# A change to a kernel

A Trainium2 kernel in raw Bass. Each change is traced through the code before it is run; then its result is given, and at the end why.

## The inputs

From the reference program:

~~~python
kernel_name = 'mk_adaln_d1_jaxref_r8_268de6'
~~~

The reference program's inputs, by name, type and shape:

~~~text
L0_attn_x: float32 [4, 512, 128]
L0_attn_norm_w: float32 [128]
L0_attn_in_w: float32 [512, 128]
L0_attn_in_b: float32 [512]
L0_attn_dwa_k: float32 [256, 1, 4]
L0_attn_dwa_b: float32 [256]
L0_attn_A: float32 [256, 16]
L0_attn_Bm: float32 [16, 256]
L0_attn_sym_k: float32 [256, 1, 9]
L0_attn_sym_b: float32 [256]
L0_attn_pw_w: float32 [256, 256]
L0_attn_pw_b: float32 [256]
L0_attn_ha_w: float32 [128, 256]
L0_attn_ha_b: float32 [128]
L0_attn_hb_w: float32 [128, 256]
L0_attn_hb_b: float32 [128]
L0_attn_fuse_w: float32 [256, 256]
L0_attn_fuse_b: float32 [256]
L0_attn_out_w: float32 [128, 256]
L0_attn_out_b: float32 [128]
L0_ffn_router_w: float32 [160, 128]
L0_ffn_expert_bias: float32 [160]
L0_ffn_w_gate: float32 [160, 64, 128]
L0_ffn_w_down: float32 [160, 128, 64]
L0_ffn_w_gate_shared: float32 [64, 128]
L0_ffn_w_down_shared: float32 [128, 64]
L0_c: float32 [4, 128]
L0_wmod: float32 [128, 768]
~~~

## The kernel

This version passes the check below. Parts that the changes do not touch are left out, as marked.

~~~python
from contextlib import ExitStack
import concourse.bass as bass
from concourse import mybir
F32 = mybir.dt.float32
F16 = mybir.dt.float16
BF16 = mybir.dt.bfloat16
ALU = mybir.AluOpType
ACT = mybir.ActivationFunctionType
AX = mybir.AxisListType
P = 128
B, L, D = 4, 512, 128
DI = 2 * D
ML = DI // P
DS, DC = 16, 4
KS = 2 * DC + 1
PADL = KS // 2
NT = L // P
E, TOPK, INTER = 160, 8, 64
ROUTED_SCALE = 2.5
BLOCKS = E // 2
BODY = 8
BODIES = BLOCKS // BODY
GROUPS = BLOCKS // 4
LAG = BODY - 1
URING = 4
OWN_DVE = (3, 7)
SLOTS = (BLOCKS - BODY) // 2
SLOTB = 2
CSLOTS = 4
LOADS = BLOCKS // SLOTB
WS = 16.0
ES_SCALE = 64.0
PIECE = 8
NPIECE = BLOCKS // PIECE
STAGING = 3
HI_LAG = 2
PIECE_AT = (2, 2, 3, 4, 5, 9, 16, 17, 17, 18, 18, 19, 20, 21, 21, 21, 25, 26, 28, 28)
PIECE_DVE = (0, 1, 3, 7, 9, 11, 13, 15, 17, 18)
V = {}
_at = 0
for _n, _w in (("norm_w", 1), ("in_b", 4), ("dwa_b", ML), ("sym_b", ML), ("pw_b", ML), ("fuse_b", ML),
               ("ha_b", 1), ("hb_b", 1), ("dwa_k", ML * DC), ("sym_k", ML * KS), ("A", ML * DS), ("BmT", ML * DS),
               ("cT", B)):
    V[_n] = (_at, _w)
    _at += _w
NV = _at
M = {}
_at = 0
for _n, _w in (("wmod", 6 * D), ("in_wT", 2 * DI), ("inv", ML * D), ("haT", ML * P), ("hbT", ML * P),
               ("pw", ML * DI), ("fuseT", ML * DI), ("outT", ML * D), ("rT", E), ("sgT", INTER)):
    M[_n] = (_at, _w)
    _at += _w
NM = _at
def build(nc, x, vecs, mats, sdT, rows, idf_c, wg, wd, out):
    c_dram = nc.dram_tensor("combine", (B, E, L), F32, kind="Internal").ap()
    with ExitStack() as ctx:
        def sb(name, shape, dt=F32):
            return ctx.enter_context(nc.sbuf_tensor(name, shape, dt))
        def sem(name):
            return ctx.enter_context(nc.semaphore(name))
        bank = [ctx.enter_context(nc.psum_tensor(f"bank{i}", [P, 512], F32)) for i in range(8)]
        up_ps, acc_ps = bank[0:URING], bank[4]
        pa, pb, pc = bank[5], bank[6], bank[7]
        vec = sb("vec", [P, NV])
        mat = sb("mat", [P, NM])
        idf = sb("idf", [P, P])
        room = [0]
        def over_mat(shape, dt=F32):
            words = shape[0] * shape[1] * (2 if dt == F16 else 4) // 4
            ap = mat[:, room[0]:room[0] + words]
            room[0] += words
            assert room[0] <= NM
            ap = ap if dt == F32 else ap.bitcast(dt)
            return ap.rearrange("p (a b) -> p a b", a=shape[0])
        sdf = sb("sdf", [INTER, P])
        brow = sb("brow", [P, E + D])
        def v(name, i=0, n=1):
            at = V[name][0] + i
            return vec[:, at:at + n]
        def m(name, i=0, n=None):
            at, w = M[name]
            return mat[:, at + i:at + (w if n is None else i + n)]
# ... lines 83 to 90 left out
        sd_h, sd_l = sb("sd_h", [INTER, P], F16), sb("sd_l", [INTER, P], F16)
        cbr = sb("cbr", [P, CSLOTS, SLOTB * L])
        jb, bz, by = sb("jb", [P, 1]), sb("bz", [P, 1]), sb("by", [P, ML])
        sct = sb("sct", [P, B])
        mod = sb("mod", [P, B, 6 * D])
        wg_h, wg_l = sb("wg_h", [P, BLOCKS * P], F16), sb("wg_l", [P, BLOCKS * P], F16)
        wd_h, wd_l = sb("wd_h", [P, BLOCKS * P], F16), sb("wd_l", [P, BLOCKS * P], F16)
        xt, h, x2, xf, ot, t1, hn = (sb(n, [P, NT, D]) for n in ("xt", "h", "x2", "xf", "ot", "t1", "hn"))
        base = xt
        hb, t2, h2 = (over_mat([NT, D]) for _ in range(3))
        xc2, t3 = t1, t2
        st, mv, st2, mv2 = sb("st", [P, NT, 6]), sb("mv", [P, NT, 2]), sb("st2", [P, NT, 6]), sb("mv2", [P, NT, 2])
        ve, rstd, ms, mse, rms, ve2, rstd2 = (sb(n, [P, NT]) for n in ("ve", "rstd", "ms", "mse", "rms", "ve2", "rstd2"))
        mhalf, eps5, eps6 = (sb(n, [P, NT]) for n in ("mhalf", "eps5", "eps6"))
        hn_h, hn_l = sb("hn_h", [P, L], F16), sb("hn_l", [P, L], F16)
        vp = sb("vp", [P, ML, L + 2 * PADL])
        z_h, z_l = sb("z_h", [P, L], F16), sb("z_l", [P, L], F16)
        cv = sb("cv", [P, ML, L])
        sbv = cv
        s_h, s_l = over_mat([ML, L], F16), sb("s_l", [P, ML, L], F16)
        gate = sb("gate", [P, ML, L])
        gy = cv
        g_h, g_l = s_h, s_l
        h2_h, h2_l = sb("h2_h", [P, B, L], F16), sb("h2_l", [P, B, L], F16)
        def routes(t):
            return t[:].rearrange("p m l -> p (m l)")[:, 0:NT * E].rearrange("p (n e) -> p n e", n=NT)
        lg, pr, rp = routes(gate), over_mat([NT, E]), routes(cv)
        cw = lg
        mx = sb("mx", [P, NT, TOPK])
        sm, sme, rs = sb("sm", [P, NT]), sb("sme", [P, NT]), sb("rs", [P, NT])
        cT0, cT1 = (t.rearrange("p n d -> p (n d)") for t in (hb, h2))
        ss = h[0:INTER].rearrange("p n d -> p (n d)")
        ss_h, ss_l = sb("ss_h", [INTER, L], F16), sb("ss_l", [INTER, L], F16)
        gw = sb("gw", [P, BODY, L])
        gw_h, gw_l = sb("gw_h", [P, BODY, L], F16), sb("gw_l", [P, BODY, L], F16)
        accs = t1[:].rearrange("p n d -> p (n d)")
        sq = hn
        stage_sb = gw[:, 0:2 * STAGING].rearrange("p (a b) l -> p a (b l)", b=2)
        gmag, gsgn = (t.rearrange("p m (u j d) -> p (m u) j d", u=2, j=2)  for t in (gw[:, 6:8],
                                                                            cbr[:, 3].rearrange("p (m l) -> p m l", m=ML)))
        scb = gate[:, 0, :].rearrange("p (b r) -> p b r", b=B)
        wf = cbr[:, 0, 0:640]
        gmat, qmat = cbr[:, 1, 0:P], cbr[:, 1, P:P + DI]
        ak, a1, bm4 = (cbr[:, 2, i * DI:(i + 1) * DI].rearrange("p (m k) -> p m k", m=ML) for i in range(3))
        s = {n: sem(n) for n in (
            "ld_idf ld_vec ld_wmod ld_mat ld_rows ld_sd x_loaded out_stored out_free ot_set cT_stored "
            "pads mhalf_set ak_set silu_c scb_set mod_ps mod_half mod_set gmag_set gsgn_set gates_set "
            "fold1 fold1_sb fold2 fold3 win_f win_hi win_lo wz_f wz_hi wz_lo wab_f wab_hi wab_lo wo_f wo_hi wo_lo jb_set bz_set by_set "
            "piece_scaled piece_hi piece_lo piece_lo_dve "
            "stats aggr ve_set rstd_set t1_set h_set sq_set mse_set rms_set hn_set hnT hnT_hi hnT_lo "
            "val_ps z_ps gate_ps v_sb z_hi z_lo conv0 conv1 gate_sb silu_b s_hi s_lo0 s_lo1 y_ps gy_set g_hi g_lo o_ps "
            "hb_set hg_set base_set t2_set x2_set stats2 aggr2 ve2_set rstd2_set xc2_set h2_set h2T h2T_hi h2T_lo "
            "lg_ps lg_set pr_set mx_set rp_set cw_set sm_set sme_set rs_set cn_set cT cT_sb xf_set "
            "sh_up sh_silu sh_hi sh_lo up_ready silu_done gw_done hi_act hi_dve lo_pool lo_dve acc_ready acc_sb accT t3_set"
        ).split()}
        cb_landed = [sem(f"cb_landed{i}") for i in range(CSLOTS)]
        ld_piece = [sem(f"ld_piece{i}") for i in range(STAGING)]
        wpiece = [wg[:, i * PIECE * P:(i + 1) * PIECE * P] for i in range(NPIECE)] + \
                 [wd[:, i * PIECE * P:(i + 1) * PIECE * P] for i in range(NPIECE)]
        xv = x.rearrange("b (n p) d -> b p n d", p=P)
        ov = out.rearrange("b (n p) d -> b p n d", p=P)
        def bc(ap, n):
            return ap.rearrange("p (t o) -> p t o", o=1).broadcast_to([P, NT, n])
        def hid(t, c):
            return t[:, bass.ds(c, 1), :].rearrange("p a l -> p (a l)")
        def modr(c, j, k=NT):
            return mod[:, bass.ds(c, 1), j * D:(j + 1) * D].broadcast_to([P, k, D])
        def cached_wait(eng, sem_, c):
            eng.wait_ge(s["ld_vec"], 16)
            eng.wait_ge(sem_, c + 1)
        def count(c, i8, k, owned=range(BODY)):
            return c * (BODIES * len(owned)) + i8 * len(owned) + sum(j <= k for j in owned)
        OTHERS = tuple(j for j in range(BODY) if j not in OWN_DVE)
        def split_wait(eng, part, c, i8, k):
            if k in OWN_DVE:
                eng.wait_ge(s[f"{part}_dve"], count(c, i8, k, OWN_DVE))
            else:
                eng.wait_ge(s["hi_act" if part == "hi" else "lo_pool"], count(c, i8, k, OTHERS))
        def before(i8, k, n):
            return (i8, k - n) if k >= n else (i8 - 1, k - n + BODY)
        def is_first(c, i8, k, n):
            return isinstance(c, int) and c == 0 and isinstance(i8, int) and i8 * BODY + k < n
        def pieces_after(n):
            return [i for i, at in enumerate(PIECE_AT) if at == n]
        def piece_wait(eng, i):
            on_dve = sum(j <= i for j in PIECE_DVE)
            if i in PIECE_DVE:
                eng.wait_ge(s["piece_lo_dve"], on_dve)
            else:
                eng.wait_ge(s["piece_lo"], i + 1 - on_dve)
        def chunks(eng, prologue, block, stage, end, finish):
            prologue()
            for k in range(BODY):
                block(0, 0, k)
            with eng.Fori(0, B - 1) as c:
                for n in range(SLOTS):
                    block(c, 1 + n // 4, n % 4 * 2)
                    block(c, 1 + n // 4, n % 4 * 2 + 1)
                    stage(c + 1, n)
                for k in range(BODY):
                    block(c, BODIES, k)
                end(c)
            with eng.Fori(1, BODIES) as i8:
                for k in range(BODY):
                    block(B - 1, i8, k)
            finish(B - 1)
        block = ctx.enter_context(nc.Block())
        @block.sync
        def _(sp):
            sp.dma_start(vec[:], vecs).then_inc(s["ld_vec"], 16)
            sp.dma_start(xt[:], xv[0]).then_inc(s["x_loaded"], 16)
            sp.dma_start(mat[:, 0:6 * D], mats[:, 0:6 * D]).then_inc(s["ld_wmod"], 16)
            sp.dma_start(mat[:, 6 * D:], mats[:, 6 * D:]).then_inc(s["ld_mat"], 16)
            sp.dma_start(sdf[:], sdT).then_inc(s["ld_sd"], 16)
            sp.dma_start(brow[:], rows.broadcast_to([P, E + D])).then_inc(s["ld_rows"], 16)
            sp.dma_start(idf[:], idf_c).then_inc(s["ld_idf"], 16)
            for i in range(2 * NPIECE):
                if i >= STAGING:
                    piece_wait(sp, i - STAGING)
                sp.dma_start(stage_sb[:, i % STAGING, :], wpiece[i]).then_inc(ld_piece[i % STAGING], 16)
            sp.sem_inc(s["out_free"], 1)
            def load_cb(c, j4, q):
                row = c_dram[bass.ds(c, 1)].rearrange("a (g h w) t -> a g h (w t)", h=2, w=4)
                g = j4 * 2 + q // 2
                src = row[:, bass.ds(g, 1), :, q % 2 * SLOTB * L:(q % 2 + 1) * SLOTB * L]\
                    .rearrange("a g h t -> (a g) h t").broadcast_to([INTER, 2, SLOTB * L])
                sp.dma_start(cbr[:, q, :], src).then_inc(cb_landed[q], 16)
            def body_cb(c, j4):
                for q in range(CSLOTS):
                    sp.wait_ge(s["gw_done"], count(c, j4 - 1, 2 * q + 1))
                    load_cb(c, j4, q)
            def store(c):
                sp.wait_ge(s["ot_set"], c + 1)
                sp.dma_start(ov[bass.ds(c, 1)].rearrange("a p n d -> (a p) n d"), ot[:]).then_inc(s["out_stored"], 16)
# ... lines 225 to 234 left out
                body_cb(c, 1)
                store(c - 1)
                with sp.Fori(2, BODIES) as j4:
                    body_cb(c, j4)
                sp.wait_ge(s["out_stored"], c * 16)
                sp.sem_inc(s["out_free"], 1)
            store(B - 1)
            sp.wait_ge(s["out_stored"], 16 * B)
        @block.gpsimd
        def _(pool):
            g = nc.gpsimd
            for t, value in ((mhalf, -0.5), (eps5, 1e-5), (eps6, 1e-6)):
                g.memset(t[:], value).then_inc(s["mhalf_set"], 1)
            pool.wait_ge(s["mhalf_set"], 3)
            for t in (ak, a1, bm4, vp[:], z_h[:], z_l[:]):
                g.memset(t, 0.0).then_inc(s["pads"], 1)
            def piece(i):
                at = slice(i % NPIECE * PIECE * P, (i % NPIECE + 1) * PIECE * P)
                hi, lo = ((wg_h, wg_l) if i < NPIECE else (wd_h, wd_l))
                pool.wait_ge(s["piece_hi"], i + 1)
                g.tensor_tensor(lo[:, at], stage_sb[:, i % STAGING, :], hi[:, at], ALU.subtract)\
                    .then_inc(s["piece_lo"], 1)
            def stage(c, n):
                if n == 0:
                    pool.wait_ge(s["aggr"], c + 1)
                    g.tensor_tensor(ve[:], mv[:, :, 1], eps5[:], ALU.add).then_inc(s["ve_set"], 1)
                    pool.wait_ge(s["ve_set"], c + 1)
                    g.tensor_tensor(rstd[:], ve[:], mhalf[:], ALU.pow).then_inc(s["rstd_set"], 1)
                elif n == 2:
                    pool.wait_ge(s["sq_set"], c + 1)
                    g.tensor_tensor(mse[:], ms[:], eps6[:], ALU.add).then_inc(s["mse_set"], 1)
                    pool.wait_ge(s["mse_set"], c + 1)
                    g.tensor_tensor(rms[:], mse[:], mhalf[:], ALU.pow).then_inc(s["rms_set"], 1)
                elif n == 11:
                    g.tensor_tensor(hb[:], h[:], outb.rearrange("p (o d) -> p o d", o=1).broadcast_to([P, NT, D]),
                                    ALU.add).then_inc(s["hb_set"], 1)
                elif n == 13:
                    pool.wait_ge(s["s_hi"], c * ML + 1)
                    g.tensor_tensor(s_l[:, 0, :], sbv[:, 0, :], s_h[:, 0, :], ALU.subtract).then_inc(s["s_lo0"], 1)
                elif n == 19:
                    pool.wait_ge(s["gates_set"], 1)
                    pool.wait_ge(s["hb_set"], c + 1)
                    g.tensor_tensor(hb[:], hb[:], modr(c, 2), ALU.mult).then_inc(s["hg_set"], 1)
                elif n == 21:
                    pool.wait_ge(s["hg_set"], c + 1)
                    g.tensor_tensor(base[:], hb[:], xt[:], ALU.add).then_inc(s["base_set"], 1)
                elif n == 23:
                    pool.wait_ge(s["aggr2"], c + 1)
                    g.tensor_tensor(ve2[:], mv2[:, :, 1], eps5[:], ALU.add).then_inc(s["ve2_set"], 1)
                    pool.wait_ge(s["ve2_set"], c + 1)
                    g.tensor_tensor(rstd2[:], ve2[:], mhalf[:], ALU.pow).then_inc(s["rstd2_set"], 1)
            def low(c, i8, k):
                if k in OTHERS:
                    split_wait(pool, "hi", c, i8, k)
                    g.tensor_tensor(gw_l[:, k, :], gw[:, k, :], gw_h[:, k, :], ALU.subtract)\
                        .then_inc(s["lo_pool"], 1)
            def prologue():
                for n in range(SLOTS):
                    if n == 11:
                        pool.wait_ge(s["ld_rows"], 16)
                        pool.wait_ge(s["gmag_set"], 1)
                    stage(0, n)
                    for i in pieces_after(n):
                        if i not in PIECE_DVE:
                            piece(i)
            chunks(pool, prologue, low, stage, lambda c: None, lambda c: None)
        @block.scalar
        def _(act):
            a = nc.scalar.activation
            def rows_of(b):
                act.wait_ge(s["mod_ps"], 2 * b + 1)
                a(mod[:, b, 0:512], up_ps[0][:], ACT.Copy).then_inc(s["mod_half"], 1)
                act.wait_ge(s["mod_ps"], 2 * b + 2)
                a(mod[:, b, 512:768], up_ps[1][:, 0:256], ACT.Copy).then_inc(s["mod_half"], 1)
            def piece(i):
                dst = (wg_h if i < NPIECE else wd_h)[:, i % NPIECE * PIECE * P:(i % NPIECE + 1) * PIECE * P]
                src = stage_sb[:, i % STAGING]
                act.wait_ge(ld_piece[i % STAGING], 16 * (i // STAGING + 1))
                if i in PIECE_DVE:
                    a(dst, src, ACT.Copy, scale=ES_SCALE).then_inc(s["piece_hi"], 1)
                else:
                    a(src, src, ACT.Copy, scale=ES_SCALE).then_inc(s["piece_scaled"], 1)
                    act.wait_ge(s["piece_scaled"], i + 1 - sum(j <= i for j in PIECE_DVE))
                    a(dst, src, ACT.Copy).then_inc(s["piece_hi"], 1)
            def setup(n):
                if n == 0:
                    act.wait_ge(s["ld_vec"], 16)
                    a(sct[:], v("cT", 0, B), ACT.Silu).then_inc(s["silu_c"], 1)
                    rows_of(0)
                elif n == 3:
                    act.wait_ge(s["win_f"], 1)
                    a(win_h[:], wf[:, 0:2 * DI], ACT.Copy).then_inc(s["win_hi"], 1)
                elif n == 5:
                    act.wait_ge(s["wz_f"], 1)
                    a(wz_h[:], wf[:, 512:640], ACT.Copy).then_inc(s["wz_hi"], 1)
                elif n == 8:
                    rows_of(1)
                elif n == 9:
                    act.wait_ge(s["fold3"], 1)
                    a(wa_h[:], up_ps[2][:, 0:DI], ACT.Copy).then_inc(s["wab_hi"], 1)
                    act.wait_ge(s["fold3"], 2)
                    a(wb_h[:].rearrange("p m o -> p (m o)"), up_ps[3][:], ACT.Copy, scale=WS).then_inc(s["wab_hi"], 1)
                    rows_of(2)
                elif n == 10:
                    rows_of(3)
                    act.wait_ge(s["mod_half"], 2 * B)
                    a(gmag, mod[:].rearrange("p b (k j d) -> p b k j d", k=2, j=3)[:, :, :, 2, :], ACT.Abs)\
                        .then_inc(s["gmag_set"], 1)
                elif n == 17:
                    a(wo_h[:].rearrange("p m d -> p (m d)"), m("outT"), ACT.Copy, scale=WS).then_inc(s["wo_hi"], 1)
                    a(wr_h[:], m("rT"), ACT.Copy, scale=ES_SCALE).then_inc(s["wo_hi"], 1)
                    a(sg_h[:], m("sgT"), ACT.Copy, scale=ES_SCALE).then_inc(s["wo_hi"], 1)
                    act.wait_ge(s["ld_sd"], 16)
                    a(sd_h[:], sdf[:], ACT.Copy, scale=ES_SCALE).then_inc(s["wo_hi"], 1)
            def stage(c, n):
                if n == 2:
                    for t in range(NT):
                        act.wait_ge(s["h_set"], c * NT + t + 1)
                        last = a(sq[:, t, :], h[:, t, :], ACT.Square, scale=D ** -0.5, accum_out=ms[:, t:t + 1])
                    last.then_inc(s["sq_set"], 1)
                elif n == 5:
                    act.wait_ge(s["hnT"], c + 1)
                    a(hn_h[:], pa[:], ACT.Copy).then_inc(s["hnT_hi"], 1)
                elif n == 7:
                    for k in range(ML):
                        act.wait_ge(s["val_ps"], c * ML + k + 1)
                        a(vp[:, k, PADL:PADL + L], (pb, pc)[k][:], ACT.Identity, bias=v("in_b", ML + k),
                          scale=1.0 / WS).then_inc(s["v_sb"], 1)
                elif n in (8, 9):
                    act.wait_ge(s["z_ps"], c + 1)
                    for k in (2 * n - 16, 2 * n - 15):
                        lo, hi = max(0, 1 - k), min(L, L + 1 - k)
                        q = slice(32 * k, 32 * k + 32)
                        a(z_h[q, lo:hi], pa[q, lo + k - 1:hi + k - 1], ACT.Identity, bias=bz[q, 0:1])\
                            .then_inc(s["z_hi"], 1)
                elif n == 10:
                    for k in range(ML):
                        act.wait_ge(s["gate_ps"], c * ML + k + 1)
                        a(gate[:, k, :], (pb, pc)[k][:], ACT.Sigmoid, bias=v("in_b", k), scale=1.0 / WS)\
                            .then_inc(s["gate_sb"], 1)
                elif n in (12, 16):
                    k = (n - 12) // 4
                    act.wait_ge(s[f"conv{k}"], c * KS + KS)
                    a(sbv[:, k, :], cv[:, k, :], ACT.Silu).then_inc(s["silu_b"], 1)
                    act.wait_ge(s["silu_b"], c * ML + k + 1)
                    a(s_h[:, k, :], sbv[:, k, :], ACT.Copy).then_inc(s["s_hi"], 1)
                elif n == 27:
                    act.wait_ge(s["h2T"], c + 1)
                    a(hid(h2_h, c), pa[:], ACT.Copy).then_inc(s["h2T_hi"], 1)
                elif n == 29:
                    act.wait_ge(s["sh_up"], c + 1)
                    a(ss, pa[0:INTER, :], ACT.Silu, scale=1.0 / ES_SCALE).then_inc(s["sh_silu"], 1)
                    act.wait_ge(s["sh_silu"], c + 1)
                    a(ss_h[:], ss, ACT.Copy).then_inc(s["sh_hi"], 1)
                elif n == 30:
                    act.wait_ge(s["lg_set"], c * 2 + 2)
                    a(pr, lg, ACT.Sigmoid).then_inc(s["pr_set"], 1)
                elif n == 34:
                    act.wait_ge(s["cT"], c + 1)
                    a(cT0, pb[:], ACT.Copy).then_inc(s["cT_sb"], 1)
                    a(cT1[0:E - P, :], pc[0:E - P, :], ACT.Copy).then_inc(s["cT_sb"], 1)
                    act.wait_ge(s["cT_sb"], c * 2 + 2)
                    dst = c_dram[bass.ds(c, 1)].rearrange("a e t -> (a e) t")
                    act.dma_start(dst[0:P, :], cT0).then_inc(s["cT_stored"], 16)
                    act.dma_start(dst[P:E, :], cT1[0:E - P, :]).then_inc(s["cT_stored"], 16)
            def high(c, i8, k):
                if k in OTHERS:
                    act.wait_ge(s["gw_done"], count(c, i8, k))
                    a(gw_h[:, k, :], gw[:, k, :], ACT.Copy).then_inc(s["hi_act"], 1)
            def sums(c):
                act.wait_ge(s["acc_ready"], c + 1)
                a(accs, acc_ps[:], ACT.Copy, scale=1.0 / ES_SCALE).then_inc(s["acc_sb"], 1)
            def hidden(c, i8, k):
                if isinstance(i8, int) and i8 == BODIES and k == LAG - 1:
                    sums(c)
                act.wait_ge(s["up_ready"], count(c, i8, k))
                a(gw[:, k, :], up_ps[k % URING][:], ACT.Silu, scale=1.0 / ES_SCALE).then_inc(s["silu_done"], 1)
                if not is_first(c, i8, k, HI_LAG):
                    high(c, *before(i8, k, HI_LAG))
                if isinstance(i8, int) and i8 == 1 and k == 0:
                    act.wait_ge(s["x2_set"], c + 1)
                    act.dma_start(xt[:], xv[bass.ds(c + 1, 1)].rearrange("a p n d -> (a p) n d"))\
                        .then_inc(s["x_loaded"], 16)
            def prologue():
                for n in range(SLOTS):
                    setup(n)
                    stage(0, n)
                    for i in pieces_after(n):
                        piece(i)
            def finish(c):
                for k in range(BODY - HI_LAG, BODY):
                    high(c, BODIES - 1, k)
                sums(c)
            chunks(act, prologue, hidden, stage, lambda c: None, finish)
        @block.vector
        def _(dve):
            e = nc.vector
            def add_one(b):
                for j in (1, 4):
                    dve.wait_ge(s["mod_half"], 2 * b + (2 if j == 4 else 1))
                    r = mod[:, b, j * D:(j + 1) * D]
                    e.tensor_scalar(r, r, 1.0, None, ALU.add).then_inc(s["mod_set"], 1)
            def gates():
                rows25 = mod[:].rearrange("p b (k j d) -> p b k j d", k=2, j=3)[:, :, :, 2, :]
                dve.wait_ge(s["gmag_set"], 1)
                e.tensor_scalar(gsgn, rows25, 0.0, None, ALU.is_ge).then_inc(s["gsgn_set"], 1)
                dve.wait_ge(s["gsgn_set"], 1)
                e.tensor_scalar(gsgn, gsgn, 2.0, -1.0, ALU.mult, ALU.add).then_inc(s["gsgn_set"], 1)
                dve.wait_ge(s["gsgn_set"], 2)
                e.tensor_scalar(gmag, gmag, 0.25, None, ALU.max).then_inc(s["gsgn_set"], 1)
                dve.wait_ge(s["gsgn_set"], 3)
                e.tensor_tensor(rows25, gsgn, gmag, ALU.mult).then_inc(s["gates_set"], 1)
                dve.wait_ge(s["gates_set"], 1)
            def setup(n):
                if n == 0:
                    dve.wait_ge(s["silu_c"], 1)
                    e.tensor_copy(scb[:], sct[:].rearrange("p (b o) -> p b o", o=1).broadcast_to([P, B, P]))\
                        .then_inc(s["scb_set"], 1)
                    dve.wait_ge(s["ld_vec"], 16)
# ... lines 454 to 461 left out
                elif n == 1:
                    add_one(0)
                    dve.wait_ge(s["mod_set"], 2)
                elif n == 2:
                    dve.wait_ge(s["ld_mat"], 16)
                    e.tensor_scalar(wf[:, 0:2 * DI], m("in_wT"), v("norm_w"), WS, ALU.mult, ALU.mult)\
                        .then_inc(s["win_f"], 1)
                elif n == 3:
                    dve.wait_ge(s["fold1"], 1)
                    e.tensor_copy(gmat[:], pc[:, 0:P]).then_inc(s["fold1_sb"], 1)
                    e.tensor_copy(qmat[:], pc[:, P:P + DI]).then_inc(s["fold1_sb"], 1)
                    e.tensor_tensor(jb[:], pc[:, 384:385], v("hb_b"), ALU.add).then_inc(s["jb_set"], 1)
                elif n == 4:
                    dve.wait_ge(s["win_hi"], 1)
                    e.tensor_tensor(win_l[:], wf[:, 0:2 * DI], win_h[:], ALU.subtract).then_inc(s["win_lo"], 1)
                    dve.wait_ge(s["fold2"], 1)
                    e.tensor_scalar(wf[:, 512:640], acc_ps[:, 0:P], v("norm_w"), WS, ALU.mult, ALU.mult)\
                        .then_inc(s["wz_f"], 1)
                    e.tensor_scalar(bz[:], acc_ps[:, 128:129], WS, None, ALU.mult).then_inc(s["bz_set"], 1)
                elif n == 6:
                    dve.wait_ge(s["wz_hi"], 1)
                    e.tensor_tensor(wz_l[:], wf[:, 512:640], wz_h[:], ALU.subtract).then_inc(s["wz_lo"], 1)
                elif n == 13:
                    dve.wait_ge(s["wab_hi"], 1)
                    e.tensor_tensor(wa_l[:], up_ps[2][:, 0:DI], wa_h[:], ALU.subtract).then_inc(s["wab_lo"], 1)
                    dve.wait_ge(s["wab_hi"], 2)
                    e.scalar_tensor_tensor(out=wb_l[:].rearrange("p m o -> p (m o)"), in0=up_ps[3][:], scalar=WS,
                                           in1=wb_h[:].rearrange("p m o -> p (m o)"), op0=ALU.mult,
                                           op1=ALU.subtract).then_inc(s["wab_lo"], 1)
                    e.tensor_tensor(by[:], up_ps[2][:, 256:256 + ML], v("fuse_b", 0, ML), ALU.add)\
                        .then_inc(s["by_set"], 1)
                    dve.wait_ge(s["by_set"], 1)
                    e.tensor_scalar(by[:], by[:], WS, None, ALU.mult).then_inc(s["by_set"], 1)
                elif n == 19:
                    gates()
                    for i, (hi, src, lo) in enumerate(((wo_h[:].rearrange("p m d -> p (m d)"), m("outT"),
                                                        wo_l[:].rearrange("p m d -> p (m d)")),
                                                       (wr_h[:], m("rT"), wr_l[:]), (sg_h[:], m("sgT"), sg_l[:]),
                                                       (sd_h[:], sdf[:], sd_l[:]))):
                        dve.wait_ge(s["wo_hi"], i + 1)
                        e.scalar_tensor_tensor(out=lo, in0=src, scalar=WS if i == 0 else ES_SCALE, in1=hi,
                                               op0=ALU.mult, op1=ALU.subtract).then_inc(s["wo_lo"], 1)
                    dve.wait_ge(s["by_set"], 2)
                elif n == 22:
                    for b in range(1, B):
                        add_one(b)
                    dve.wait_ge(s["gates_set"], 1)
                    dve.wait_ge(s["ld_rows"], 16)
            def piece(i):
                at = slice(i % NPIECE * PIECE * P, (i % NPIECE + 1) * PIECE * P)
                hi, lo = ((wg_h, wg_l) if i < NPIECE else (wd_h, wd_l))
                dve.wait_ge(s["piece_hi"], i + 1)
                e.scalar_tensor_tensor(out=lo[:, at], in0=stage_sb[:, i % STAGING, :], scalar=ES_SCALE, in1=hi[:, at],
                                       op0=ALU.mult, op1=ALU.subtract).then_inc(s["piece_lo_dve"], 1)
            def row(c, j):
                return mod[:, bass.ds(c, 1), j * D:(j + 1) * D].rearrange("p a d -> p (a d)")
            def conv(c, mm, k):
                src = vp[:, mm, k:k + L]
                if k == 0:
                    dve.wait_ge(s["v_sb"], c * ML + mm + 1)
                    e.tensor_scalar(cv[:, mm, :], src, v("sym_k", mm * KS), v("sym_b", mm), ALU.mult, ALU.add)\
                        .then_inc(s[f"conv{mm}"], 1)
                else:
                    dve.wait_ge(s[f"conv{mm}"], c * KS + k)
                    e.scalar_tensor_tensor(out=cv[:, mm, :], in0=src, scalar=v("sym_k", mm * KS + k),
                                           in1=cv[:, mm, :], op0=ALU.mult, op1=ALU.add).then_inc(s[f"conv{mm}"], 1)
            def rests(c, *taps):
                for k in taps:
                    lo, hi = max(0, 1 - k), min(L, L + 1 - k)
                    q = slice(32 * k, 32 * k + 32)
                    dve.wait_ge(s["z_hi"], c * DC + k + 1)
                    e.scalar_tensor_tensor(out=z_l[q, lo:hi], in0=pa[q, lo + k - 1:hi + k - 1], scalar=bz[q, 0:1],
                                           in1=z_h[q, lo:hi], op0=ALU.add, op1=ALU.subtract).then_inc(s["z_lo"], 1)
            def stage(c, n):
# ... lines 536 to 570 left out
                elif n in (19, 20):
# ... lines 572 to 574 left out
                    e.scalar_tensor_tensor(out=gy[:, k, :], in0=(pb, pc)[k][:], scalar=by[:, k:k + 1],
                                           in1=gate[:, k, :], op0=ALU.add, op1=ALU.mult).then_inc(s["gy_set"], 1)
                elif n == 21:
                    dve.wait_ge(s["gy_set"], c * ML + ML)
# ... lines 579 to 622 left out
                elif n == 31:
# ... lines 624 to 626 left out
                    for t in range(NT):
                        last = e.max(mx[:, t, :], pr[:, t, :])
                    last.then_inc(s["mx_set"], 1)
                    cached_wait(dve, s["mx_set"], c)
# ... lines 631 to 645 left out
            def parts(c, i8, k):
                if k in OWN_DVE:
                    dve.wait_ge(s["gw_done"], count(c, i8, k))
                    e.tensor_copy(gw_h[:, k, :], gw[:, k, :]).then_inc(s["hi_dve"], 1)
                    split_wait(dve, "hi", c, i8, k)
                    e.tensor_tensor(gw_l[:, k, :], gw[:, k, :], gw_h[:, k, :], ALU.subtract).then_inc(s["lo_dve"], 1)
            def weigh(c, i8, k):
                dve.wait_ge(s["silu_done"], count(c, i8, k))
                dve.wait_ge(cb_landed[k // 2], c * (16 * LOADS // CSLOTS) + i8 * 16 + 16)
                e.tensor_tensor(gw[:, k, :], gw[:, k, :], cbr[:, k // 2, k % 2 * L:(k % 2 + 1) * L], ALU.mult)\
                    .then_inc(s["gw_done"], 1)
                if not is_first(c, i8, k, 1):
                    parts(c, *before(i8, k, 1))
            def prologue():
                for n in range(SLOTS):
                    setup(n)
                    stage(0, n)
                    for i in pieces_after(n):
                        if i in PIECE_DVE:
                            piece(i)
                e.tensor_copy(xf[:], x2[:]).then_inc(s["xf_set"], 1)
            def result(c):
                dve.wait_ge(s["accT"], c + 1)
                e.tensor_tensor(t3[:], pa[:].rearrange("p (n d) -> p n d", d=D), modr(c, 5), ALU.mult)\
                    .then_inc(s["t3_set"], 1)
                dve.wait_ge(s["out_free"], c + 1)
                dve.wait_ge(s["t3_set"], c + 1)
                e.tensor_tensor(ot[:], t3[:], xf[:], ALU.add).then_inc(s["ot_set"], 1)
            def end(c):
                result(c)
                dve.wait_ge(s["ot_set"], c + 1)
                e.tensor_copy(xf[:], x2[:]).then_inc(s["xf_set"], 1)
            def finish(c):
                parts(c, BODIES - 1, BODY - 1)
                result(c)
            chunks(dve, prologue, weigh, stage, end, finish)
        @block.tensor
        def _(pe):
            mm = nc.tensor.matmul
            def split(dst, lhs, rhs, start=True, stop=True):
                (lh, ll), (rh, rl) = lhs, rhs
                mm(dst, lh, rh, start=start, stop=False)
                mm(dst, ll, rh, start=False, stop=False)
                return mm(dst, lh, rl, start=False, stop=stop)
            def rows_of(b):
                if b:
                    pe.wait_ge(s["mod_half"], 2 * b)
                mm(up_ps[0][:], scb[:, b, :], m("wmod", 0, 512)).then_inc(s["mod_ps"], 1)
                mm(up_ps[1][:, 0:256], scb[:, b, :], m("wmod", 512, 256)).then_inc(s["mod_ps"], 1)
            def setup(n):
                if n == 0:
                    pe.wait_ge(s["ld_wmod"], 16)
                    pe.wait_ge(s["scb_set"], 1)
                    rows_of(0)
                    pe.wait_ge(s["ld_mat"], 16)
                    pe.wait_ge(s["ak_set"], ML * (2 * DC + 1))
                    for k in range(ML):
                        mm(pc[:, 0:P], m("haT", k * P, P), bm4[:, k, :], start=(k == 0), stop=(k == ML - 1))
                    for k in range(ML):
                        mm(pc[:, P:P + DI], m("hbT", k * P, P), m("pw", k * DI, DI), start=(k == 0),
                           stop=(k == ML - 1))
                    for k in range(ML):
                        last = mm(pc[:, 384:385], m("hbT", k * P, P), v("pw_b", k), start=(k == 0),
                                  stop=(k == ML - 1))
                    last.then_inc(s["fold1"], 1)
                    for k in range(ML):
                        mm(acc_ps[:, 0:P], m("inv", k * D, D), ak[:, k, :], start=(k == 0), stop=(k == ML - 1))
                    for k in range(ML):
                        mm(acc_ps[:, 128:129], ak[:, k, :], v("in_b", ML + k), start=(k == 0), stop=False)
                    for k in range(ML):
                        last = mm(acc_ps[:, 128:129], a1[:, k, :], v("dwa_b", k), start=False, stop=(k == ML - 1))
                    last.then_inc(s["fold2"], 1)
                    pe.wait_ge(s["ld_idf"], 16)
                elif n == 7:
                    pe.wait_ge(s["win_lo"], 1)
                    pe.wait_ge(s["wz_lo"], 1)
                elif n == 8:
                    pe.wait_ge(s["fold1_sb"], 2)
                    pe.wait_ge(s["jb_set"], 1)
                    mm(up_ps[2][:, 0:DI], gmat[:], m("fuseT", 0, DI))
                    for k in range(ML):
                        mm(up_ps[2][:, 256 + k:257 + k], m("fuseT", k * P, P), v("ha_b"), start=True, stop=False)
                        last = mm(up_ps[2][:, 256 + k:257 + k], m("fuseT", DI + k * P, P), jb[:], start=False,
                                  stop=True)
                    last.then_inc(s["fold3"], 1)
                    for k in range(ML):
                        last = mm(up_ps[3][:, k * DI:(k + 1) * DI], qmat[:, k * P:(k + 1) * P], m("fuseT", DI, DI))
                    last.then_inc(s["fold3"], 1)
                elif n == 9:
                    for b in range(1, B):
                        rows_of(b)
                elif n == 16:
                    pe.wait_ge(s["wab_lo"], 2)
                    pe.wait_ge(s["by_set"], 1)
                elif n == 22:
                    pe.wait_ge(s["wo_lo"], 4)
            hnT = (hn_h[:], hn_l[:])
            def stage(c, n):
                if n == 5:
                    pe.wait_ge(s["hn_set"], c + 1)
                    for t in range(NT):
                        last = nc.tensor.transpose(pa[:, t * P:(t + 1) * P], hn[:, t, :], idf[:])
                    last.then_inc(s["hnT"], 1)
                elif n == 7:
                    pe.wait_ge(s["hnT_lo"], c + 1)
                    for k in range(ML):
                        w = slice(DI + k * P, DI + (k + 1) * P)
                        split((pb, pc)[k][:], (win_h[:, w], win_l[:, w]), hnT).then_inc(s["val_ps"], 1)
                    split(pa[:], (wz_h[:], wz_l[:]), hnT).then_inc(s["z_ps"], 1)
                elif n == 8:
                    for k in range(ML):
                        pe.wait_ge(s["v_sb"], c * ML + k + 1)
                        w = slice(k * P, (k + 1) * P)
                        split((pb, pc)[k][:], (win_h[:, w], win_l[:, w]), hnT).then_inc(s["gate_ps"], 1)
                elif n == 16:
                    pe.wait_ge(s["gate_sb"], c * ML + ML)
                    pe.wait_ge(s["s_lo0"], c + 1)
                    for k in range(ML):
                        w = slice(k * P, (k + 1) * P)
                        split((pb, pc)[k][:], (wb_h[:, 0, w], wb_l[:, 0, w]), (s_h[:, 0, :], s_l[:, 0, :]), stop=False)
                elif n == 19:
                    pe.wait_ge(s["s_lo1"], c + 1)
                    pe.wait_ge(s["z_lo"], c * DC + DC)
                    for k in range(ML):
                        w = slice(k * P, (k + 1) * P)
                        split((pb, pc)[k][:], (wb_h[:, 1, w], wb_l[:, 1, w]), (s_h[:, 1, :], s_l[:, 1, :]),
                              start=False, stop=False)
                        split((pb, pc)[k][:], (wa_h[:, w], wa_l[:, w]), (z_h[:], z_l[:]), start=False)\
                            .then_inc(s["y_ps"], 1)
                elif n == 23:
                    pe.wait_ge(s["g_lo"], c + 1)
                    for t in range(NT):
                        q = slice(t * P, (t + 1) * P)
                        for i in range(ML):
                            last = split(pa[:, t * D:(t + 1) * D], (g_h[:, i, q], g_l[:, i, q]),
                                         (wo_h[:, i, :], wo_l[:, i, :]), start=(i == 0), stop=(i == ML - 1))
                    last.then_inc(s["o_ps"], 1)
                elif n == 27:
                    pe.wait_ge(s["h2_set"], c * NT + NT)
                    for t in range(NT):
                        last = nc.tensor.transpose(pa[:, t * P:(t + 1) * P], h2[:, t, :], idf[:])
                    last.then_inc(s["h2T"], 1)
                elif n == 29:
                    pe.wait_ge(s["h2T_lo"], c + 1)
                    for t in range(NT):
                        q = slice(t * P, (t + 1) * P)
                        last = split((pb, pc)[t // 2][:, t % 2 * E:(t % 2 + 1) * E],
                                     (hid(h2_h, c)[:, q], hid(h2_l, c)[:, q]), (wr_h[:], wr_l[:]))
                        if t % 2:
                            last.then_inc(s["lg_ps"], 1)
                    split(pa[0:INTER, :], (sg_h[:], sg_l[:]), (hid(h2_h, c), hid(h2_l, c))).then_inc(s["sh_up"], 1)
                elif n == 34:
                    pe.wait_ge(s["cn_set"], c + 1)
                    for t in range(NT):
                        nc.tensor.transpose(pb[:, t * P:(t + 1) * P], cw[:, t, 0:P], idf[:])
                        last = nc.tensor.transpose(pc[0:E - P, t * P:(t + 1) * P], cw[:, t, P:E], idf[:])
                    last.then_inc(s["cT"], 1)
            def weights(i8, k):
                return bass.ds(((i8 % BODIES if isinstance(i8, int) else i8) * BODY + k) * P, P)
            def down(c, i8, k):
                split_wait(pe, "lo", c, i8, k)
                w = weights(i8, k)
                return split(acc_ps[:], (wd_h[:, w], wd_l[:, w]), (gw_h[:, k, :], gw_l[:, k, :]), start=False,
                             stop=(k == BODY - 1 and isinstance(i8, int) and i8 == BODIES - 1))
            def products(c, i8, k):
                if not is_first(c, i8, k, URING):
                    pe.wait_ge(s["silu_done"], count(c, *before(i8, k, URING)))
                w = weights(i8, k)
                chunk = c + 1 if isinstance(i8, int) and i8 == BODIES else c
                split(up_ps[k % URING][:], (wg_h[:, w], wg_l[:, w]), (hid(h2_h, chunk), hid(h2_l, chunk)))\
                    .then_inc(s["up_ready"], 1)
                if isinstance(i8, int) and i8 % BODIES == 0 and k == LAG:
                    if i8:
                        pe.wait_ge(s["acc_sb"], c + 1)
                    pe.wait_ge(s["sh_lo"], chunk + 1)
                    split(acc_ps[:], (sd_h[:], sd_l[:]), (ss_h[:], ss_l[:]), stop=False)
                if not is_first(c, i8, k, LAG):
                    last = down(c, *before(i8, k, LAG))
                    if isinstance(i8, int) and i8 == BODIES and k == LAG - 1:
                        last.then_inc(s["acc_ready"], 1)
            def prologue():
                for n in range(SLOTS):
                    setup(n)
                    stage(0, n)
                piece_wait(pe, max(i for i in range(2 * NPIECE) if i not in PIECE_DVE))
                piece_wait(pe, max(PIECE_DVE))
            def end(c):
                for t in range(NT):
                    last = nc.tensor.transpose(pa[:, t * P:(t + 1) * P], accs[:, t * P:(t + 1) * P], idf[:])
                last.then_inc(s["accT"], 1)
            def finish(c):
                for k in range(BODY - LAG, BODY):
                    last = down(c, BODIES - 1, k)
                last.then_inc(s["acc_ready"], 1)
                pe.wait_ge(s["acc_sb"], c + 1)
                end(c)
            chunks(pe, prologue, products, stage, end, finish)
_W = "L0_attn_"
_F = "L0_ffn_"
def kernel(**inputs):
    import numpy as np
    import concourse.bacc as bacc
    from concourse.bass_utils import run_bass_kernel_spmd
    a = {k: np.asarray(t) for k, t in inputs.items()}
    def blocks(t):
        return np.concatenate(np.split(t.reshape(t.shape[0], -1), t.shape[0] // P), 1)
    w = {k[len(_W):]: t for k, t in a.items() if k.startswith(_W)}
    f = {k[len(_F):]: t for k, t in a.items() if k.startswith(_F)}
    vecs = np.concatenate([blocks(t) for t in (
        w["norm_w"], w["in_b"], w["dwa_b"], w["sym_b"], w["pw_b"], w["fuse_b"], w["ha_b"], w["hb_b"],
        w["dwa_k"], w["sym_k"], w["A"], w["Bm"].T, a["L0_c"].T)], 1)
    mats = np.concatenate([blocks(t) for t in (
        a["L0_wmod"], w["in_w"].T, w["in_w"][DI:], w["ha_w"].T, w["hb_w"].T, w["pw_w"], w["fuse_w"].T, w["out_w"].T,
        f["router_w"].T, f["w_gate_shared"].T)], 1)
    rows = np.concatenate([f["expert_bias"], w["out_b"]])[None]
    wg = f["w_gate"].reshape(GROUPS, 2, 4, INTER, D).transpose(4, 0, 2, 3, 1).reshape(D, BLOCKS * P)
    wd = f["w_down"].reshape(GROUPS, 2, 4, D, INTER).transpose(4, 1, 0, 2, 3).reshape(P, BLOCKS * D)
    arrays = {"x": w["x"], "vecs": vecs, "mats": mats, "sdT": f["w_down_shared"].T, "rows": rows,
              "idf": np.eye(P, dtype=np.float32), "wg": wg, "wd": wd}
    arrays = {f"{k}_dram": np.ascontiguousarray(t) for k, t in arrays.items()}
    nc = bacc.Bacc("TRN2", target_bir_lowering=False, num_devices=1)
    args = [nc.dram_tensor(k, t.shape, mybir.dt.from_np(t.dtype), kind="ExternalInput").ap()
            for k, t in arrays.items()]
    out = nc.dram_tensor("out_dram", (B, L, D), F32, kind="ExternalOutput").ap()
# ... lines 870 to 873 left out
~~~

## The check

Each version is built for the chip and then run in the instruction-level simulator with its race detector on. The run must end, and the outputs must be finite and agree with the reference within bounds. A version can fail by a data race, a semaphore race, a deadlock, NaN or inf, wrong values, a read of memory that it has not written, or a refusal by the build. The simulator fills memory that was never written with NaN and refuses most reads of bytes that still belong to an earlier tile.

## Change 1, to the kernel above

~~~diff
--- before.py
+++ after.py
@@ -32,10 +32,10 @@
 ES_SCALE = 64.0
 PIECE = 8
 NPIECE = BLOCKS // PIECE
-STAGING = 3
+STAGING = 4
 HI_LAG = 2
-PIECE_AT = (2, 2, 3, 4, 5, 9, 16, 17, 17, 18, 18, 19, 20, 21, 21, 21, 25, 26, 28, 28)
-PIECE_DVE = (0, 1, 3, 7, 9, 11, 13, 15, 17, 18)
+PIECE_AT = (2, 2, 3, 4, 5, 16, 16, 17, 18, 19, 20, 21, 21, 22, 26, 28, 34, 34, 34, 34)
+PIECE_DVE = (0, 1, 3, 9, 11, 14, 15, 16, 17, 18, 19)
 V = {}
 _at = 0
 for _n, _w in (("norm_w", 1), ("in_b", 4), ("dwa_b", ML), ("sym_b", ML), ("pw_b", ML), ("fuse_b", ML),
@@ -126,9 +126,9 @@
         accs = t1[:].rearrange("p n d -> p (n d)")
         sq = hn
         stage_sb = gw[:, 0:2 * STAGING].rearrange("p (a b) l -> p a (b l)", b=2)
-        gmag, gsgn = (t.rearrange("p m (u j d) -> p (m u) j d", u=2, j=2)  for t in (gw[:, 6:8],
+        gmag, gsgn = (t.rearrange("p m (u j d) -> p (m u) j d", u=2, j=2)  for t in (cbr[:, 2].rearrange("p (m l) -> p m l", m=ML),
                                                                             cbr[:, 3].rearrange("p (m l) -> p m l", m=ML)))
-        scb = gate[:, 0, :].rearrange("p (b r) -> p b r", b=B)
+        scb = cbr[:, 1, 384:384 + B * P].rearrange("p (b r) -> p b r", b=B)
         wf = cbr[:, 0, 0:640]
         gmat, qmat = cbr[:, 1, 0:P], cbr[:, 1, P:P + DI]
         ak, a1, bm4 = (cbr[:, 2, i * DI:(i + 1) * DI].rearrange("p (m k) -> p m k", m=ML) for i in range(3))
@@ -182,6 +182,8 @@
             prologue()
             for k in range(BODY):
                 block(0, 0, k)
+            if eng is nc.tensor:
+                piece_wait(eng, 2 * NPIECE - 1)
             with eng.Fori(0, B - 1) as c:
                 for n in range(SLOTS):
                     block(c, 1 + n // 4, n % 4 * 2)
@@ -265,7 +267,7 @@
                     g.tensor_tensor(mse[:], ms[:], eps6[:], ALU.add).then_inc(s["mse_set"], 1)
                     pool.wait_ge(s["mse_set"], c + 1)
                     g.tensor_tensor(rms[:], mse[:], mhalf[:], ALU.pow).then_inc(s["rms_set"], 1)
-                elif n == 11:
+                elif n == 17:
                     g.tensor_tensor(hb[:], h[:], outb.rearrange("p (o d) -> p o d", o=1).broadcast_to([P, NT, D]),
                                     ALU.add).then_inc(s["hb_set"], 1)
                 elif n == 13:
@@ -290,7 +292,7 @@
                         .then_inc(s["lo_pool"], 1)
             def prologue():
                 for n in range(SLOTS):
-                    if n == 11:
+                    if n == 17:
                         pool.wait_ge(s["ld_rows"], 16)
                         pool.wait_ge(s["gmag_set"], 1)
                     stage(0, n)
@@ -335,12 +337,11 @@
                     act.wait_ge(s["fold3"], 2)
                     a(wb_h[:].rearrange("p m o -> p (m o)"), up_ps[3][:], ACT.Copy, scale=WS).then_inc(s["wab_hi"], 1)
                     rows_of(2)
-                elif n == 10:
+                elif n == 17:
                     rows_of(3)
                     act.wait_ge(s["mod_half"], 2 * B)
                     a(gmag, mod[:].rearrange("p b (k j d) -> p b k j d", k=2, j=3)[:, :, :, 2, :], ACT.Abs)\
                         .then_inc(s["gmag_set"], 1)
-                elif n == 17:
                     a(wo_h[:].rearrange("p m d -> p (m d)"), m("outT"), ACT.Copy, scale=WS).then_inc(s["wo_hi"], 1)
                     a(wr_h[:], m("rT"), ACT.Copy, scale=ES_SCALE).then_inc(s["wo_hi"], 1)
                     a(sg_h[:], m("sgT"), ACT.Copy, scale=ES_SCALE).then_inc(s["wo_hi"], 1)
@@ -407,6 +408,8 @@
             def hidden(c, i8, k):
                 if isinstance(i8, int) and i8 == BODIES and k == LAG - 1:
                     sums(c)
+                if is_first(c, i8, k, BODY) and k % 2 == 0:
+                    piece_wait(act, 2 * NPIECE - STAGING + k // 2)
                 act.wait_ge(s["up_ready"], count(c, i8, k))
                 a(gw[:, k, :], up_ps[k % URING][:], ACT.Silu, scale=1.0 / ES_SCALE).then_inc(s["silu_done"], 1)
                 if not is_first(c, i8, k, HI_LAG):
@@ -492,7 +495,7 @@
                         .then_inc(s["by_set"], 1)
                     dve.wait_ge(s["by_set"], 1)
                     e.tensor_scalar(by[:], by[:], WS, None, ALU.mult).then_inc(s["by_set"], 1)
-                elif n == 19:
+                elif n == 18:
                     gates()
                     for i, (hi, src, lo) in enumerate(((wo_h[:].rearrange("p m d -> p (m d)"), m("outT"),
                                                         wo_l[:].rearrange("p m d -> p (m d)")),
@@ -827,8 +830,9 @@
                 for n in range(SLOTS):
                     setup(n)
                     stage(0, n)
+                for i in range(2 * NPIECE - STAGING - 2, 2 * NPIECE - STAGING):
+                    piece_wait(pe, i)
                 piece_wait(pe, max(i for i in range(2 * NPIECE) if i not in PIECE_DVE))
-                piece_wait(pe, max(PIECE_DVE))
             def end(c):
                 for t in range(NT):
                     last = nc.tensor.transpose(pa[:, t * P:(t + 1) * P], accs[:, t * P:(t + 1) * P], idf[:])
~~~

### Trace

1. The diff, in order.
 - `STAGING` 3→4: `stage_sb` = `gw[:, 0:8]`, with four `ld_piece` semaphores. `PIECE_AT` and `PIECE_DVE` (now 11 entries) move pieces between steps and engines.
 - `gmag`: `gw[:, 6:8]` → `cbr[:, 2]`. `scb`: `gate[:, 0]` → `cbr[:, 1, 384:896]`.
 - `chunks`: a tensor-only `piece_wait(eng, 19)`.
 - Pool `hb` add and its `gmag_set` wait: n 11→17.
 - ScalarE `rows_of(3)` and `gmag`: n 10→17.
 - `hidden`: `piece_wait(act, 16 + k // 2)` for even k of the first body.
 - VectorE `gates()` and the `wo_lo` group: n 19→18.
 - PE prologue: waits on pieces 14, 15 and the last Pool piece; `piece_wait(pe, max(PIECE_DVE))` removed.

2. Shapes. A piece is 8·128 = 1024 words and a slot is 2 rows × 512 = 1024, so four slots fill the eight rows of `gw` exactly. `PIECE_AT` has 20 entries, non-decreasing. `scb` needs 4·128 = 512 words, 384..895 of 1024, beside `qmat`, which ends at 383. `gmag` is [128, 4, 2, 128] = 1024 words, the same form as `gsgn`. No SBUF allocation grows, and each operand stays fp32 SBUF.

3. Can the piece pipeline deadlock? The load of piece i waits for piece i-4.
 - Piece 5 (n 16) needs 1 (VectorE n 2); 6 needs 2 (Pool n 3); 7 (n 17) needs 3 (VectorE n 4); 8 (n 18) needs 4 (Pool n 5).
 - 9 (n 19) needs 5 and 10 (n 20) needs 6, both Pool n 16. 11 (n 21) needs 7 (Pool n 17); 12 (n 21) needs 8 (Pool n 18).
 - 13 (n 22) needs 9 (VectorE n 19); 14 (n 26) needs 10 (Pool n 20); 15 (n 28) needs 11 (VectorE n 21).
 - 16 to 19 (n 34) need 12, 13 (Pool n 21, 22) and 14, 15 (VectorE n 26, 28).
 Every requirement lies at an earlier step. SP reaches the `cbr` loads only after issuing piece 19, and nothing in the prologue needs those loads: `cb_landed` is first awaited in `weigh`. No cycle here.

4. Counts. Non-VectorE pieces are 2, 4, 5, 6, 7, 8, 10, 12, 13. For 13, `on_dve` is 5 (0, 1, 3, 9, 11), so `piece_lo` must reach 14-5 = 9, all of Pool's increments. For 15 the VectorE count is 7; for 16..19 it is 8..11. `piece_scaled` uses the same subtraction: for 13 it waits 9, after the ninth scaling. Each semaphore has one incrementing engine.

5. Does the first body overwrite staging still in use? ScalarE writes `gw[:, k, :]`. Piece 16 lies in rows 0-1, 17 in 2-3, 18 in 4-5, 19 in 6-7. `hidden(0,0,0)` waits `piece_lo_dve` ≥ 8, k=2 waits 9, k=4 waits 10, k=6 waits 11. That increment follows VectorE's last read of the slot. ScalarE's own read feeds `piece_hi`, which VectorE awaited, and the DMA landing was awaited through `ld_piece`. Rows 1, 3, 5, 7 follow the same waits. Inside the Fori loops `c` is no int and `is_first` is false, so the wait is emitted only once per even k. This hazard is covered.

6. Does PE read weights before they exist? Before `products(0,0,0)` it has Pool pieces through 13 and VectorE pieces through 15: all of `wg` (0-9) and `wd` pieces 10-15. Pieces 16-19 hold `wd` blocks 48-79, first used at i8=6. Whether `eng is nc.tensor` holds for the block's argument is not visible. If it is true, PE waits for 11, which VectorE reaches without the main loop. If false, PE at (1,2) waits `silu_done` of (0,6), which ScalarE issued only after `piece_lo_dve` ≥ 11. Block 48 comes far later. Both readings are ordered.

7. Moved `rows_of(3)`. PE issues its matmuls at n 9 once `mod_half` ≥ 6, which ScalarE gives at n 9. Banks up_ps[0] and [1] then hold them until ScalarE reads at n 17. Does anything overwrite them? The folds use up_ps[2] and [3]; `products` comes after the prologue, whose `wo_lo` ≥ 4 wait depends on `wo_hi`, issued after those reads. VectorE's n 13 reads are in other banks. PE reads `scb` at n 9, and ScalarE's `gate` write at n 10 no longer touches it, which the delay required.

8. `gmag` over `ak`, `a1`, `bm4` (words 0..767 of slot 2). Their last readers are PE's n 0 folds. ScalarE waits `mod_ps` ≥ 8 before writing `gmag`, and the Trainium skill (tensor-engine page) states that matmuls complete in program order, so the folds are done. The first `cbr` load is in left-out lines; its data needs the `cT` store, which follows `cn_set`, produced by VectorE after `gates()`. Data order through the store protects `gmag`, `gsgn` and `scb`, provided the unseen load awaits the store.

9. `hb` lies at `mat[:, 0:512]`, over `wmod`. PE reads `wmod` for `rows_of(3)`; Pool's wait on `gmag_set` at n 17 comes after those matmuls. Does another writer now come too early? `t2` starts at word 512, but the printed dependency chain places it around the residual; its stage is left out. PE's read remains at n 9, so its issue place is unchanged. `s_h` at 1536..2047 does not touch `wmod`. `h` is still valid at n 17: the visible later overwrite is `ss` at n 29, after `hg_set`, `base_set` and the h2 chain. In the loop, moving the write later only gives the previous `cT0` store more time. n 19 still waits `hb_set`.

10. Does VectorE n 18 deadlock on ScalarE n 17? ScalarE passes stage 16 only after nine `conv1` steps, whose placement is left out. The passing version had VectorE piece 7 at n 17 waiting on ScalarE's piece 7 at n 17, after that same `conv1` wait. So the taps must be issued by VectorE's stage 17, before the new `gates()`. ScalarE n 17 also needs `mod_ps` 8 and `ld_sd`, both free of VectorE n 18.

11. `gates()` at n 18: all eight `mod_half` increments precede `gmag`. It writes rows 2 and 5, while `add_one` touches 1 and 4. Pool n 19 waits `gates_set`. The `wo_lo` operands sit at word 3584 and above, past every overlay (which end at 2688). PE n 22 still waits for 4.

12. Weighing. No fault was found. The riskiest new access is the first body's ScalarE write into `gw` rows that still hold pieces 16-19, closed by `piece_wait(act, 2 * NPIECE - STAGING + k // 2)`. What remains uncertain are left-out stage lines. The forecast is a pass.

Verdict before the run: it passes the check (chance of passing: 90 in 100).

### Result

The version passed the check.

## Why change 1 passed

A near version failed with a data race:

~~~text
RaceCondition: Single-core race (core 0)
READ(gate) without proper synchronization with prior op WRITE(gate) which is Activation instruction #30, but this READ is only synchronized with Activation instructions through #27.
Prior Instruction I-737 : ACT Activation wait:S[gate_ps]>=1 out=[dt.float32@gate_set:[[1024, 128], [1, 512]]] in=[dt.float32@bank6_set:[[512, 128], [1, 512]], dt.float32@vec_set+1:[[109, 128], [1, 1]], 0.0625, 0] func=ActivationFunctionType.Sigmoid  update:S[gate_sb]++1
[cut]
~~~

From that version to this one:

~~~diff
--- before.py
+++ after.py
@@ -129,5 +129,5 @@
         gmag, gsgn = (t.rearrange("p m (u j d) -> p (m u) j d", u=2, j=2)  for t in (cbr[:, 2].rearrange("p (m l) -> p m l", m=ML),
                                                                             cbr[:, 3].rearrange("p (m l) -> p m l", m=ML)))
-        scb = gate[:, 0, :].rearrange("p (b r) -> p b r", b=B)
+        scb = cbr[:, 1, 384:384 + B * P].rearrange("p (b r) -> p b r", b=B)
         wf = cbr[:, 0, 0:640]
         gmat, qmat = cbr[:, 1, 0:P], cbr[:, 1, P:P + DI]
~~~

PE's `rows_of(b)` matmuls read `scb[:, b, :]` at n 9, for b = 3 as late as `mod_half` ≥ 6. In the passing kernel `scb` was `gate[:, 0, :]`. What protected it was ScalarE's `rows_of(3)` at n == 10: `setup(n)` runs before `stage(0, n)`, so ScalarE waited for `mod_ps` 7 and 8 before the Sigmoid wrote `gate[:, k, :]`.

The change moves `rows_of(3)` to n == 17. At n 10 ScalarE has then waited only for `mod_ps` ≥ 6, and `gate_ps` ≥ 1 comes from PE matmuls issued at n 8, before those reads. Nothing orders the gate write behind the b = 3 matmuls.

The near version has exactly this. Its message names the Sigmoid write I-737 with `wait:S[gate_ps]>=1`, and a READ(gate) synchronized only through Activation #27 while the write is #30. The reader is not named; likely it is a PE matmul for b = 3.

This version has `scb = cbr[:, 1, 384:384 + B * P]`, words 384 to 895 of a 1024-word slot, beside `qmat`, which ends at 383. The gate write no longer touches it. The deciding rule, that two unordered accesses by different engines to the same bytes, one of them a write, fail, comes from the message and the stated check.

On a chip. No chip run of this version is shown, and a pass in the simulator leaves that open.

The trace in hindsight. The forecast was right. Step 7 decided it: PE reads `scb` at n 9, and the moved `rows_of(3)` made the new place necessary. Step 12 ranked the `gw` staging rows riskiest instead; their waits hold too.

False: step 5, "Inside the Fori loops `c` is no int": the last loop passes `B - 1` = 3; `is_first` is false there because c is not 0. False: step 11, "at word 3584 and above": `outT` starts at 768+512+256+256+256+512+512 = 3072, and `sdf` is not in `mat`. The overlays end at 2688, so its conclusion stands.

Steps 8, 9 and 10 rested partly on left-out lines. The pass settles, for the simulator, the unseen `cbr` load and the `conv1` placement. It does not show how `eng is nc.tensor` evaluates.

To carry over. When a change delays a wait on one engine, list the buffers whose reuse that wait was silently ordering, aliases such as `scb` in `gate` included, and check that each is moved or ordered again.
